# A change to a kernel

A Trainium2 kernel in raw Bass. Each change is traced through the code before it is run; then its result is given, and at the end why.

## The inputs

From the reference program:

~~~python
kernel_name = 'mk_gps_d1_gnn_r8_88e38e'
~~~

The reference program's inputs, by name, type and shape:

~~~text
x: float32 [6250, 256]
src: int32 [200000]
dst: int32 [200000]
L0_gnn_W1: float32 [256, 128]
L0_gnn_b1: float32 [128]
L0_gnn_W2: float32 [128, 1]
L0_gnn_b2: float32 [1]
L0_mix_kln_weight: float32 [8, 1, 32]
L0_mix_kln_bias: float32 [8, 1, 32]
L0_mix_vln_weight: float32 [8, 1, 32]
L0_mix_vln_bias: float32 [8, 1, 32]
L0_ffn_router_w1: float32 [256, 128]
L0_ffn_router_b1: float32 [128]
L0_ffn_router_w2: float32 [128, 6]
L0_ffn_router_b2: float32 [6]
L0_ffn_expert_w1: float32 [6, 256, 256]
L0_ffn_expert_b1: float32 [6, 256]
L0_ffn_expert_w2: float32 [6, 256, 256]
L0_ffn_expert_b2: float32 [6, 256]
L0_ffn_expert_w3: float32 [6, 256, 256]
L0_ffn_expert_b3: float32 [6, 256]
~~~

## The kernel

This version passes the check below. Parts that the changes do not touch are left out, as marked.

~~~python
from contextlib import ExitStack
import numpy as np
import concourse.bass as bass
from concourse import mybir
ALU = mybir.AluOpType
ACT = mybir.ActivationFunctionType
AX = mybir.AxisListType
F32 = mybir.dt.float32
I32 = mybir.dt.int32
U32 = mybir.dt.uint32
P = 128
NODES, DIM = 6250, 256
EDGES = 200000
HID = 128
HEADS = 8
HEAD_DIM = DIM // HEADS
EXPERTS = 6
HALVES = DIM // P
LN_EPS = 1e-5
HEAD_EPS = 1e-5
BLOCKS = -(-NODES // P)
LAST_ROWS = NODES - (BLOCKS - 1) * P
ROW = DIM + 1
LEVELS = 18
COLS = -(-EDGES // P**2) * P
HALF = 2**LEVELS // P // 2
TAIL = COLS - HALF
TURNED = 7
LAG = 2
STATS_AFTER = ((2, 0), (3, 0))
FRONT_FIRST = (1, 6)
FRONT_AT = {(8, 6): (6, 7), (9, 6): (7, 9), (10, 6): (9, 10), (11, 10): (10, 11), (11, 6): (11, 13), (12, 11): (13, 14),
            (12, 6): (14, 15), (13, 12): (15, 16), (13, 6): (16, 18), (14, 13): (18, 19), (14, 6): (19, 20), (15, 14): (20, 22)}
FRONT_END = ((15, 6), (16, 15), (16, 6))
GATED_AT = {(17, 16): (0, 24), (17, 6): (24, 49)}
MIX_AT = {(18, 17): (0, 5), (18, 6): (5, 8)}
MIX_AFTER = {2: 8, 8: 9, 14: 10, 20: 11, 26: 12}
MIX_FIRST = 8
MIX_TILES = 4
MIX_BATCHES = -(-BLOCKS // MIX_TILES)
Y_SLOTS = 4
LOAD_ROWS = 125
LOAD_COLS = EDGES // LOAD_ROWS
DST_BITS = 13
DST_MASK = 2**DST_BITS - 1
BLOCK_SHIFT = DST_BITS + 7
KEY_BASE = 0x38000000
PAD_KEY = float(np.array([KEY_BASE | (BLOCKS * P) << DST_BITS], np.int32).view(np.float32)[0])
CHUNKS = -(-EDGES // P)
TILES = COLS // P
GROUP = 16
GROUPS_PER_BLOCK = 2
STEPS_PER_BLOCK = GROUP * GROUPS_PER_BLOCK
STEPS = STEPS_PER_BLOCK * BLOCKS
assert STEPS >= CHUNKS
SHARED = 2
SHARED_AT = BLOCKS + 1
CUT_ROUNDS = -(-(CHUNKS + BLOCKS - 1) // STEPS_PER_BLOCK)
CUT_STEPS = CUT_ROUNDS * STEPS_PER_BLOCK
assert COLS >= CUT_STEPS + STEPS_PER_BLOCK and COLS >= STEPS + STEPS_PER_BLOCK
PLACES = 8
SUM_BANKS = 4
assert STEPS_PER_BLOCK % SUM_BANKS == 0
BANK = 512
PICKS = 3
RUNS = ((0, 4), (4, 8), (8, 12), (12, GROUP))
NORM_PIECES = 10
def pieces(first, second, third, **others):
    places = dict(first=first, second=second, third=third, add=[at + 1 for at in third], **others)
    assert first[-1] < places["move"] and places["begin"] < min(places["add"][0], places["norm"] + 4)
    assert max(places["add"][-1], places["share"] + 1) <= places["spread"] < STEPS_PER_BLOCK
    return places
BESIDE = pieces([5 * e for e in range(EXPERTS)], [5 * e + 2 for e in range(EXPERTS)], [5 * e + 4 for e in range(EXPERTS)],
                gates=1, bias=2, begin=3, norm=6, root=12, turn=18, router=20, logits=22, peak=24, probs=26, top=27, index=28,
                share=29, move=30, spread=31)
ALONE = pieces([0, 1, 4, 8, 12, 16], [2, 5, 9, 13, 17, 20], [6, 10, 14, 18, 21, 23],
               gates=0, bias=1, begin=2, norm=0, root=7, turn=10, router=12, logits=14, peak=16, probs=18, top=19, index=20,
               share=21, move=17, spread=24)
def splits(level):
    return level not in (TURNED, LEVELS - 1, LEVELS)
def exchanges_before(level, bit):
    return level * (level - 1) // 2 + level - 1 - bit
def has_lone(bit, half):
    return distance(bit) >= P and bit >= TURNED and half == (bit < LEVELS - 1)
def stored_pairs(bit, half):
    if half == 0:
        return 0, HALF
    return HALF, COLS if bit < TURNED or distance(bit) < P else HALF + TAIL // (2 * P) * 2 * P
def instructions(level, bit, half):
    if bit == LEVELS - 1:
        return 2 if half == 0 else 1
    both_signs = bit == level - 1 and splits(level) and not (half == 1 and 4 * distance(bit) > TAIL and bit >= TURNED)
    return (4 if both_signs else 2) + has_lone(bit, half)
def instructions_before(level, bit, half):
    return sum(instructions(k, b, half) for k in range(1, level + 1) for b in range(k) if k < level or b > bit)
def turns_before(level, bit):
    if level <= TURNED:
        return 0
    return 2 * (level - TURNED - 1) + (2 if bit < TURNED else 1)
def is_after_turn(level, bit):
    return level > TURNED and bit in (level - 1, TURNED - 1)
def distance(bit):
    return 2**bit if bit < TURNED else 2 ** (bit - TURNED)
assert HALF // 2 < TAIL < HALF // 2 + 2 * P
def gps_layer(nc, a, out, y_table, kept_keys):
    with ExitStack() as ctx:
        def sb(name, shape, dt=F32):
            return ctx.enter_context(nc.sbuf_tensor(name, shape, dt))
        def sem(name):
            return ctx.enter_context(nc.semaphore(name))
# ... lines 111 to 122 left out
        N_FIELDS = 6
# ... lines 124 to 141 left out
        gathered = gath_mem[:, 0:GROUP * ROW].rearrange("p (s n) -> p s n", s=GROUP)
        onehot = sort_mem[:, :].rearrange("p (s n) -> p s n", s=STEPS_PER_BLOCK)
        used = [0]
        def early(n):
            at = used[0]
            used[0] += n
            assert used[0] <= (SHARED_AT + SHARED) * ROW
            return acc_mem[:, at:at + n]
        def slots(t, n=2):
            return t.rearrange("p (s n) -> p s n", s=n)
# ... lines 152 to 165 left out
        def after(n):
            at = late[0]
            late[0] += n
            assert late[0] <= HALVES * BLOCKS * P
            return feat_mem[:, at:at + n]
# ... lines 171 to 193 left out
        step_idx = sb("step_idx", [P, STEPS_PER_BLOCK], U32)
        front_at = [2 * COLS]
        def in_front(n):
            at = front_at[0]
            front_at[0] += n
            assert front_at[0] <= GROUP * ROW
            return gath_mem[:, at:at + n]
# ... lines 201 to 209 left out
        exp_sum, top, top_i, top_f, top_w = after(2), after(8), after(8).bitcast(U32), after(2), after(4)
        gate_1, gate_2, gates = (after(EXPERTS) for _ in range(3))
        probs = sb("probs", [P, 8])
        counts = after(8)[0:BLOCKS, :]
        turned = ctx.enter_context(nc.psum_tensor("turned", [P, 4 * BANK], F32))
        front = ctx.enter_context(nc.psum_tensor("front", [P, 4 * BANK], F32))
        def bank(i):
            return front[:, i * BANK:(i + 1) * BANK]
# ... lines 218 to 251 left out
        S = {name: sem(name) for name in names}
# ... lines 253 to 257 left out
        rows_in = [sem(f"rows_in{i}") for i in range(GROUP)]
        N_CONSTS = 16
        SPREAD_LINKS = 3
        N_SMALL = 13
        N_MIX_LOADS = 6
        FULL = BLOCKS - 1
        PAIRS = FULL // 2
        TABLE_PARTS = ((0, P), (P, HALF), (HALF, COLS))
        X_PARTS = ((0, 21), (21, BLOCKS))
        N_NORM, N_ROUTE = 8, 10
        FFN_LINKS = N_NORM + N_ROUTE
        def sides(t, bit, half):
            if bit == LEVELS - 1:
                return t[:, 0:TAIL].unsqueeze(1), t[:, HALF:COLS].unsqueeze(1)
            if bit == LEVELS - 2 and half == 1:
                return t[:, HALF:HALF + TAIL - HALF // 2].unsqueeze(1), t[:, HALF + HALF // 2:COLS].unsqueeze(1)
            at, to = stored_pairs(bit, half)
            pairs = t[:, at:to].rearrange("p (g t d) -> p g t d", t=2, d=distance(bit))
            return pairs[:, :, 0, :], pairs[:, :, 1, :]
        def lone(t, bit):
            if bit == LEVELS - 1:
                return t[:, TAIL:HALF]
            if bit == LEVELS - 2:
                return t[:, HALF + TAIL - HALF // 2:HALF + HALF // 2]
            return t[:, stored_pairs(bit, 1)[1]:COLS]
        ordered = keys[exchanges_before(LEVELS + 1, LEVELS) % 2]
# ... lines 284 to 286 left out
        def _(sp):
# ... lines 288 to 292 left out
            sp.wait_ge(S["x_zeroed"], 1)
            sp.dma_start(base[0:LAST_ROWS, FULL, :], a["x"][FULL * P:NODES, :]).then_inc(x_loaded[1], 16)
            sp.dma_start(gnn_w1[:, :, :], a["L0_gnn_W1"].rearrange("(h p) n -> p h n", p=P)).then_inc(S["small_loaded"], 16)
            sp.dma_start(gnn_b1[:, :], a["L0_gnn_b1"].rearrange("(p o) -> p o", o=1)).then_inc(S["small_loaded"], 16)
# ... lines 297 to 303 left out
            with nc.allow_non_contiguous_dma(reason="biases and head weights with the feature on the partition, once"):
                for bias, name in ((b1, "L0_ffn_expert_b1"), (b2, "L0_ffn_expert_b2")):
                    for h in range(HALVES):
                        sp.dma_start(bias[:, :, h], a[name][:, h * P:(h + 1) * P].rearrange("e p -> p e")).then_inc(S["small_loaded"], 16)
                for t, name in ((k_col_w, "kln_weight"), (k_col_b, "kln_bias")):
                    for h in range(HALVES):
# ... lines 310 to 314 left out
            with sp.Fori(0, FULL // Y_SLOTS) as i:
                for s in range(Y_SLOTS):
                    sp.wait_ge(S["y_ready"], Y_SLOTS * i + s + 1)
                    sp.dma_start(y_table[bass.ds((Y_SLOTS * i + s) * P, P), :], y_out[:, s, :]).then_inc(y_stored[s], 16)
            sp.wait_ge(S["y_ready"], BLOCKS)
            sp.dma_start(y_table[FULL * P:BLOCKS * P, :], y_out[:, 0, :]).then_inc(y_stored[0], 16)
            for half in range(2):
                sp.wait_ge(sorted_half[half], instructions_before(LEVELS, -1, half))
# ... lines 323 to 327 left out
            def store_all(first):
                with sp.Fori(0, FULL) as b:
                    sp.wait_ge(S["ey_added"], 1 + EXPERTS * (first + b + 1))
                    sp.dma_start(out[bass.ds(b * P, P), :], y_acc).then_inc(S["row_stored"], 16)
                sp.wait_ge(S["ey_added"], 1 + EXPERTS * (first + BLOCKS))
                sp.dma_start(out[FULL * P:NODES, :], y_acc[0:LAST_ROWS, :]).then_inc(S["row_stored"], 16)
                sp.wait_ge(S["row_stored"], 1 + 16 * (first + BLOCKS))
            store_all(0)
            sp.wait_ge(S["flag_ready"], 1)
            sp.wait_ge(S["kept_stored"], 16)
            with sp.If(sp.value_load(late_flag[:, :], min_val=0, max_val=1)):
                sp.wait_ge(S["onehot_ready"], STEPS + GROUP)
                sp.wait_ge(S["sum_ps"], STEPS + STEPS_PER_BLOCK)
                sp.dma_start(ordered, kept_keys).then_inc(S["kept_loaded"], 16)
                store_all(BLOCKS)
        @block.gpsimd
        def _(pool):
            nc.gpsimd.memset(base[:, FULL, :], 0.0).then_inc(S["x_zeroed"], 1)
            nc.gpsimd.iota(row_no[:, :], pattern=[[0, 1]], base=0, channel_multiplier=1).then_inc(S["consts"], 1)
            nc.gpsimd.iota(bound[:, :], pattern=[[1, BLOCKS + 1]], base=0, channel_multiplier=0).then_inc(S["consts"], 1)
# ... lines 348 to 353 left out
            nc.gpsimd.memset(ones[:, :], 1.0).then_inc(S["consts"], 1)
            nc.gpsimd.memset(probs[:, :], -1.0).then_inc(S["consts"], 1)
            nc.gpsimd.memset(minus_half[:, :], -0.5).then_inc(S["consts"], 1)
            nc.gpsimd.memset(minus_one[:, :], -1.0).then_inc(S["consts"], 1)
# ... lines 358 to 382 left out
            nc.gpsimd.tensor_tensor(centre[:, :], centre[:, :], ident[:, :], ALU.add).then_inc(S["consts"], 1)
            pool.nop().then_inc(S["zed_ready"], 1)
            for part, (at, to) in enumerate(X_PARTS):
                mean, variance, scale, shift = x_mean_var[:, at:to, 0], x_mean_var[:, at:to, 1], x_rstd[:, at:to], x_bias[:, at:to]
# ... lines 387 to 440 left out
            pool.wait_ge(S["pool_step"], n + 7 + 3 * HALVES)
            nc.gpsimd.tensor_tensor(kv_a, kv_a, same_head[:, :].unsqueeze(1).broadcast_to([P, HALVES, P]),
                                    ALU.mult).then_inc(S["pool_step"], 1)
            pool.wait_ge(S["pool_step"], n + 8 + 3 * HALVES)
            nc.gpsimd.tensor_scalar(kv_a, kv_a, 1.0 / NODES, None, ALU.mult).then_inc(S["pool_step"], 1)
            pool.wait_ge(S["pool_step"], n + 9 + 3 * HALVES)
            nc.gpsimd.tensor_tensor(kv[:, :, :], kv_a, ident[:, :].unsqueeze(1).broadcast_to([P, HALVES, P]),
                                    ALU.add).then_inc(S["kv_final"], 1)
            pool.wait_ge(S["kv_final"], 1)
            for s in range(Y_SLOTS):
                pool.wait_ge(y_stored[s], 16 * (FULL // Y_SLOTS + (s == 0)))
            nc.gpsimd.memset(acc_mem[:, :], 0.0).then_inc(S["acc_zeroed"], 1)
            def gather_round(i, staged_before):
                for g in range(GROUPS_PER_BLOCK):
                    pool.wait_ge(S["idx_staged"], GROUPS_PER_BLOCK * i + g + 1 + staged_before)
                    for start, end in RUNS:
                        pool.wait_ge(S["sum_ps"], STEPS_PER_BLOCK * i + g * GROUP + end + STEPS_PER_BLOCK - GROUP)
                        pool.nop().then_inc(S["slot_free"], 1)
                        for slot in range(start, end):
                            j = g * GROUP + slot
                            nc.gpsimd.indirect_dma_start(
                                out=gathered[:, slot, :], out_offset=None, in_=y_table,
                                in_offset=bass.IndirectOffsetOnAxis(ap=step_idx[:, j:j + 1], axis=0)).then_inc(rows_in[slot], 16)
            with nc.gpsimd.Fori(0, BLOCKS) as i:
                gather_round(i, 0)
            pool.wait_ge(S["flag_ready"], 1)
            with nc.gpsimd.If(pool.value_load(late_flag[:, :], min_val=0, max_val=1)):
                pool.wait_ge(S["sum_added"], SUM_BANKS + STEPS)
                pool.wait_ge(S["kept_loaded"], 16)
                nc.gpsimd.iota(step_no, pattern=[[1, CUT_STEPS]], base=0, channel_multiplier=0,
                               allow_small_or_imprecise_dtypes=True).then_inc(S["cut_consts"], 1)
                nc.gpsimd.memset(neg_block, -float(P)).then_inc(S["cut_consts"], 1)
                nc.gpsimd.memset(acc_w, float(ROW)).then_inc(S["cut_consts"], 1)
                pool.wait_ge(S["counts_ps"], 1)
                nc.gpsimd.memset(acc_mem[:, :], 0.0).then_inc(S["acc_zeroed"], 1)
                with nc.gpsimd.Fori(0, CUT_ROUNDS) as i:
                    gather_round(i + BLOCKS, 1)
        @block.scalar
        def _(act):
            act.nop().then_inc(S["h1_ready"], HALVES)
            act.nop().then_inc(S["h2_ready"], HALVES)
            act.wait_ge(S["small_loaded"], 16 * N_SMALL)
            act.wait_ge(x_loaded[0], 16)
            act.wait_ge(S["x_norm"], 1)
            def norm(u, tiles):
                act.wait_ge(S["xT_ps"], u)
                for s in range(tiles):
                    act.wait_ge(S["x_norm"], 1)
                    nc.scalar.activation(xs[:, s, :], base[:, 2 * u + s, :], ACT.Identity, bias=x_bias[:, bass.ds(2 * u + s, 1)],
                                         scale=x_rstd[:, bass.ds(2 * u + s, 1)]).then_inc(S["xs_ready"], 1)
            def keep_turned(u, tiles):
                act.wait_ge(S["xT_ps"], u + 1)
                act.wait_ge(S["dev_ps"], u)
                act.wait_ge(S["xT_filed"], u)
                nc.scalar.activation(xsT[:, :, 0:tiles * P], ps_xT[:, :, 0:tiles * P], ACT.Copy).then_inc(S["xT_ready"], 1)
            def file_turned(u, tiles):
                act.wait_ge(S["xT_ready"], u + 1)
                act.wait_ge(S["x_norm"], 1)
                nc.scalar.activation(xnT[:, :, bass.ds(2 * P * u, tiles * P)], xsT[:, :, 0:tiles * P], ACT.Copy).then_inc(S["xT_filed"], 1)
            def front_round(u):
                tiles, next_tiles, far_tiles = (2 if not isinstance(u, int) or u + k < PAIRS else 1 for k in range(3))
# ... lines 502 to 504 left out
                act.wait_ge(S["hid_ps"], u + 1)
                nc.scalar.activation(hid[:, 0:tiles * P], ps_hid[:, 0:tiles * P], ACT.Relu, bias=gnn_b1[:, 0:1]).then_inc(S["hid_ready"], 1)
                following = not isinstance(u, int) or u + 1 <= PAIRS
                if following:
# ... lines 509 to 527 left out
            def finish_front():
                act.wait_ge(S["z_summed"], 1 + PAIRS + 1)
                nc.scalar.activation(kv_a, ps_z[:, :, 0:P], ACT.Copy).then_inc(S["z_copied"], 1)
                nc.scalar.activation(z_sum, ps_z[:, :, P], ACT.Copy).then_inc(S["z_copied"], 1)
                nc.scalar.activation(gate, ps_logit, ACT.Sigmoid, bias=gnn_b2[:, 0:1]).then_inc(S["gate_ready"], 1)
                act.wait_ge(S["z_row_ps"], HALVES)
                nc.scalar.activation(z_row, ps_z_row, ACT.Copy).then_inc(S["z_row_ready"], 1)
            def gated(t):
                s = t % Y_SLOTS
                act.wait_ge(S["y_params"], 2)
                if t >= Y_SLOTS:
                    act.wait_ge(y_stored[s], 16 * (t // Y_SLOTS))
                nc.scalar.activation(y_out[:, s, 0:DIM], base[:, t, :], ACT.Identity, bias=y_bias[:, t:t + 1], scale=y_scale[:, t:t + 1])
                nc.scalar.activation(y_out[:, s, DIM:ROW], gate[:, t:t + 1], ACT.Copy).then_inc(S["y_ready"], 1)
            def keep_mixed(batch):
                at, to = batch * MIX_TILES, min(batch * MIX_TILES + MIX_TILES, BLOCKS)
                act.wait_ge(S["mix_ps"], batch + 1)
                act.wait_ge(S["y_ready"], to)
                nc.scalar.activation(base[:, at:to, :], ps_mix[batch % 2][:, 0:to - at, :], ACT.Copy).then_inc(S["mix_done"], 1)
            def copy_upper(level, bit):
                into = keys[exchanges_before(level, bit) % 2]
                for half in range(2):
                    act.wait_ge(half_turned[half], turns_before(level, bit))
                    if bit == LEVELS - 1 and half == 0:
                        act.nop().then_inc(upper_copied[0], 1)
                    else:
                        nc.scalar.activation(sides(into, bit, half)[1], sides(turned, bit, half)[1], ACT.Copy).then_inc(upper_copied[half], 1)
# ... lines 555 to 568 left out
            def keep_rel(part):
                at, to = TABLE_PARTS[part]
                act.wait_ge(S["fields_ready"], 2 * part + 2)
                nc.scalar.activation(step_rel[:, at:to], step_rel[:, at:to].bitcast(I32), ACT.Copy).then_inc(S["rel_ready"], 1)
            def stage(i, t, g):
                at = slice(g * GROUP, (g + 1) * GROUP)
                act.wait_ge(S["sum_ps"], STEPS_PER_BLOCK * i + GROUP * (g + 1))
                nc.scalar.activation(step_idx[:, at], step_dst[:, bass.ds(STEPS_PER_BLOCK * t + GROUP * g, GROUP)],
                                     ACT.Copy).then_inc(S["idx_staged"], 1)
            def relu(m, slot, ps_done, ps, sb_t, bias, ready):
                act.wait_ge(ps_done, m + 1)
                for h in range(HALVES):
                    nc.scalar.activation(sb_t[:, slot % 2, h, :], ps[:, h, :], ACT.Relu, bias=bias[:, slot, h:h + 1]).then_inc(ready, 1)
            def act_round(i, t, n, steps, experts, lead, mixing=False):
                places = BESIDE if steps else ALONE
                for j in range(STEPS_PER_BLOCK):
# ... lines 585 to 599 left out
                    if lead and j == places["root"]:
                        act.wait_ge(S["x2_var"], n + 2)
                        nc.scalar.activation(rstd[:, 1:2], mean_var[:, 1:2], ACT.Sqrt, bias=ln_eps[:, 0:1]).then_inc(S["x2_std"], 1)
                    if lead and j == places["turn"]:
                        act.wait_ge(S["x2T_ps"], n + 2)
                        nc.scalar.activation(next_T, ps_x2T, ACT.Copy).then_inc(S["x2T_ready"], 1)
                    if lead and j == places["router"]:
                        act.wait_ge(S["router_ps"], n + 2)
                        nc.scalar.activation(router_hid, ps_router, ACT.Relu, bias=router_b1[:, 0:1]).then_inc(S["router_ready"], 1)
                    if lead and j == places["peak"]:
                        act.wait_ge(S["logit_max_ready"], n + 2)
# ... lines 611 to 650 left out
        def _(pe):
            pe.nop().then_inc(S["z_summed"], 1)
            pe.nop().then_inc(S["sum_ps"], STEPS_PER_BLOCK)
            pe.wait_ge(S["consts"], N_CONSTS)
            pe.wait_ge(S["small_loaded"], 16 * N_SMALL)
            pe.wait_ge(S["z_zeroed"], 1)
            def turn_rows(u, tiles):
                pe.wait_ge(S["xs_ready"], 2 * u + tiles)
                pe.wait_ge(S["xT_ready"], u)
                for s in range(tiles):
                    for h in range(HALVES):
                        last = nc.tensor.transpose(ps_xT[:, h, s * P:(s + 1) * P], xs[:, s, h * P:(h + 1) * P], ident[:, :])
                last.then_inc(S["xT_ps"], 1)
            def sum_z(u, tiles):
                pe.wait_ge(S["zed_ready"], 1 + u + 1)
                for s in range(tiles):
                    for h in range(HALVES):
                        part = zed[:, HALVES * s + h, :]
                        last = nc.tensor.matmul(ps_z[:, h, :], part[:, 0:P], part, start=False, stop=False, skip_group_check=True)
                last.then_inc(S["z_summed"], 1)
# ... lines 671 to 705 left out
            def finish_front():
                sum_z(PAIRS, 1)
                pe.wait_ge(S["diag_ready"], HALVES)
                for h in range(HALVES):
                    nc.tensor.matmul(ps_z_row[:, h, :], ones[:, :], diag_sum[:, h, :], start=True, stop=True).then_inc(S["z_row_ps"], 1)
            def mix(batch):
                if batch == 0:
                    pe.wait_ge(S["kv_final"], 1)
                if batch >= 2:
                    pe.wait_ge(S["mix_done"], batch - 1)
                for t in range(batch * MIX_TILES, min(batch * MIX_TILES + MIX_TILES, BLOCKS)):
                    sums = ps_mix[batch % 2][:, t % MIX_TILES, :]
                    nc.tensor.matmul(sums, ident[:, :], base[:, t, :], start=True, stop=False)
                    for h in range(HALVES):
                        last = nc.tensor.matmul(sums[:, h * P:(h + 1) * P], xnT[:, h, t * P:(t + 1) * P], kv[:, h, :],
                                                start=False, stop=(h == 1))
                last.then_inc(S["mix_ps"], 1)
            def turn(level, bit):
                held = keys[exchanges_before(level, bit) % 2]
                for half in range(2):
                    pe.wait_ge(sorted_half[half], instructions_before(level, bit, half))
                    for at in range(half * HALF, COLS if half else HALF, P):
                        last = nc.tensor.transpose(turned[:, at:at + P], held[:, at:at + P], ident[:, :])
                    last.then_inc(half_turned[half], 1)
# ... lines 730 to 741 left out
            for half in range(2):
                pe.wait_ge(sorted_half[half], instructions_before(LEVELS, -1, half))
                for at in range(half * HALF, COLS if half else HALF, P):
                    last = nc.tensor.transpose(turned[:, at:at + P], ordered[:, at:at + P], ident[:, :])
                last.then_inc(S["sorted_turned"], 1)
            pe.wait_ge(S["mix_done"], MIX_FIRST)
            pe.wait_ge(S["place_ready"], 1)
            for c in range(TILES):
                last = nc.tensor.matmul(front[0:1, c * P:c * P + P], place[:, c:c + 1], ident[:, :], start=True, stop=True)
            last.then_inc(S["places_ps"], 1)
            pe.wait_ge(S["fields_ready"], 2 * len(TABLE_PARTS))
            pe.wait_ge(S["marks_ready"], 2)
            nc.tensor.matmul(ps_row_sums, ones[:, :], row_sums, start=True, stop=True).then_inc(S["marks_ps"], 1)
            def step(i, j, marked_before):
                slot, group = j % GROUP, j // GROUP
                for start, end in RUNS:
                    if slot == start:
                        pe.wait_ge(S["onehot_ready"], STEPS_PER_BLOCK * i + group * GROUP + end + marked_before)
                pe.wait_ge(S["sum_added"], STEPS_PER_BLOCK * i + j + 1)
                pe.wait_ge(rows_in[slot], 16 * (GROUPS_PER_BLOCK * i + group + 1))
                nc.tensor.matmul(ps_sum[j % SUM_BANKS], onehot[:, j, :], gathered[:, slot, :], start=True,
                                 stop=True).then_inc(S["sum_ps"], 1)
            def first_layer(n, e):
                m = EXPERTS * n + e
                pe.wait_ge(S["h1_ready"], HALVES * m + HALVES)
                if e == 0:
                    pe.wait_ge(S["this_ready"], n + 1)
                for o in range(HALVES):
                    for h in range(HALVES):
                        last = nc.tensor.matmul(ps_h1[:, o, :], w1[:, e, h, o * P:(o + 1) * P], this_T[:, h, :],
                                                start=(h == 0), stop=(h == 1))
                last.then_inc(S["h1_ps"], 1)
            def second_layer(m, e):
                pe.wait_ge(S["h2_ready"], HALVES * m + HALVES)
                pe.wait_ge(S["h1_ready"], HALVES * m + 2 * HALVES)
                for o in range(HALVES):
                    for h in range(HALVES):
                        last = nc.tensor.matmul(ps_h2[:, o, :], w2[:, e, h, o * P:(o + 1) * P], h1_T[:, e % 2, h, :],
                                                start=(h == 0), stop=(h == 1))
                last.then_inc(S["h2_ps"], 1)
            def third_layer(m, e):
                pe.wait_ge(S["ey_added"], m + 1)
                pe.wait_ge(S["h2_ready"], HALVES * m + 2 * HALVES)
                for h in range(HALVES):
                    last = nc.tensor.matmul(ps_y, h2_T[:, e % 2, h, :], w3[:, e, h, :], start=(h == 0), stop=(h == 1))
                last.then_inc(S["ey_ps"], 1)
            def pe_round(i, n, steps, experts, lead, mixing=False, marked_before=0):
                places = BESIDE if steps else ALONE
                for j in range(STEPS_PER_BLOCK):
                    if steps:
                        step(i, j, marked_before)
                    if mixing and j in MIX_AFTER:
                        mix(MIX_AFTER[j])
                    if experts and j == places["gates"]:
                        pe.wait_ge(S["gates_ready"], n + 1)
                        nc.tensor.transpose(ps_gates_T, gates[:, :], ident[:, :]).then_inc(S["gatesT_ps"], 1)
                    if experts and j == places["bias"]:
                        pe.wait_ge(S["gatesT_ready"], n + 1)
                        nc.tensor.matmul(ps_b3, gates_T, b3[:, :], start=True, stop=True).then_inc(S["b3_ps"], 1)
                    if experts and j in places["first"]:
                        first_layer(n, places["first"].index(j))
                    if experts and j in places["second"]:
                        second_layer(EXPERTS * n + places["second"].index(j), places["second"].index(j))
                    if experts and j in places["third"]:
                        third_layer(EXPERTS * n + places["third"].index(j), places["third"].index(j))
                    if lead and j == places["turn"]:
                        pe.wait_ge(S["x2_norm"], n + 2)
                        pe.wait_ge(S["y_begun"], n + 1)
                        for h in range(HALVES):
                            last = nc.tensor.transpose(ps_x2T[:, h, :], xn2[:, h * P:(h + 1) * P], ident[:, :])
                        last.then_inc(S["x2T_ps"], 1)
                    if lead and j == places["router"]:
                        pe.wait_ge(S["x2T_ready"], n + 2)
                        for h in range(HALVES):
                            last = nc.tensor.matmul(ps_router, router_w1[:, h, :], next_T[:, h, :], start=(h == 0), stop=(h == 1))
                        last.then_inc(S["router_ps"], 1)
                    if lead and j == places["logits"]:
                        pe.wait_ge(S["router_ready"], n + 2)
                        nc.tensor.matmul(ps_l, router_hid, router_w2[:, :], start=True, stop=False)
                        nc.tensor.matmul(ps_l, ones[0:1, :], router_b2[:, :], start=False, stop=True).then_inc(S["logits_ps"], 1)
            pe.wait_ge(S["places_ready"], 1)
            pe.wait_ge(S["flag_step"], 7)
            pe_round(0, -2, True, False, False, mixing=True)
            pe.wait_ge(S["mix_done"], MIX_BATCHES)
            pe_round(1, -1, True, False, True)
            pe.wait_ge(S["weights_loaded"], 16 * 3 * EXPERTS)
            with nc.tensor.Fori(2, BLOCKS) as i:
                pe_round(i, i - 2, True, True, True)
            pe_round(None, BLOCKS - 2, False, True, True)
            pe_round(None, BLOCKS - 1, False, True, False)
            pe.wait_ge(S["flag_ready"], 1)
            with nc.tensor.If(pe.value_load(late_flag[:, :], min_val=0, max_val=1)):
                pe.wait_ge(S["sum_added"], SUM_BANKS + STEPS)
                pe.wait_ge(S["ey_added"], 1 + EXPERTS * BLOCKS)
                pe.wait_ge(S["below_ready"], 4)
                for n, (which, at) in enumerate(((0, 0), (0, 1), (1, 1))):
                    last = nc.tensor.matmul(ps_counts[:, n:n + 1], below[:, which, at:at + BLOCKS], ones[:, 0:1], start=True, stop=True)
                last.then_inc(S["counts_ps"], 1)
                pe.wait_ge(S["counts_ready"], 2)
                nc.tensor.matmul(ps_end, upto[:, :], counts[:, 4:5], start=True, stop=True).then_inc(S["ends_ps"], 1)
                pe.wait_ge(S["past_ready"], 2)
# ... lines 843 to 871 left out
        def _(dve):
            dve.nop().then_inc(S["sum_added"], SUM_BANKS)
            dve.nop().then_inc(S["ey_added"], 1)
            dve.nop().then_inc(S["row_stored"], 1)
            nc.vector.memset(bank(3), 0.0).then_inc(S["z_zeroed"], 1)
            nc.vector.memset(keys[1], PAD_KEY).then_inc(S["key_step"], 1)
# ... lines 878 to 894 left out
            def statistics(part):
                at, to = X_PARTS[part]
                dve.wait_ge(x_loaded[part], 16 * (part + 1))
                dve.wait_ge(S["x_zeroed"], 1)
                per = 7
                with nc.vector.Fori(at // per, to // per) as t:
                    for k in range(per):
                        nc.vector.bn_stats(x_stats[:, per * t + k, :], base[:, per * t + k, :]).then_inc(S["x_stat"], 1)
                dve.wait_ge(S["x_stat"], to)
                for t in range(at, to):
                    nc.vector.bn_aggr(x_mean_var[:, t, :], x_stats[:, t, :]).then_inc(S["x_stats_ready"], 1)
            def exchange(level, bit, half):
# ... lines 907 to 925 left out
                else:
                    runs = lower.shape[1]
                    for r in range(min(runs, len(negated))):
# ... lines 929 to 931 left out
                        for t in range(2):
                            nc.vector.scalar_tensor_tensor(outs[t][:, pick_runs, :], pair[1 - n], -1.0, pair[n], ALU.mult,
                                                           ops[t]).then_inc(sorted_half[t if both else half], 1)
                if has_lone(bit, half):
                    if first and level >= LEVELS - 1:
# ... lines 937 to 950 left out
            def fields(part):
                at, to = TABLE_PARTS[part]
                dve.wait_ge(S["sorted_turned"], 1 if to <= HALF else 2)
                bits = turned[:, at:to].bitcast(I32)
                nc.vector.tensor_scalar(step_dst[:, at:to].bitcast(I32), bits, DST_MASK, None, ALU.bitwise_and).then_inc(S["fields_ready"], 1)
                nc.vector.tensor_scalar(step_rel[:, at:to].bitcast(I32), bits, DST_BITS, P - 1, ALU.logical_shift_right,
                                        ALU.bitwise_and).then_inc(S["fields_ready"], 1)
# ... lines 958 to 998 left out
            def check_chunks():
# ... lines 1000 to 1011 left out
                nc.vector.tensor_reduce(unfit[:, 2 * BLOCKS + 1:2 * BLOCKS + 2], unfit[:, 0:2 * BLOCKS + 1], AX.X, ALU.max).then_inc(S["flag_step"], 1)
                dve.wait_ge(S["flag_step"], 8)
                nc.vector.tensor_scalar(late_flag[:, :], unfit[:, 2 * BLOCKS + 1:2 * BLOCKS + 2], 1.0, None, ALU.min).then_inc(S["flag_ready"], 1)
                dve.wait_ge(S["flag_ready"], 1)
            def mark(first, step, at, count):
                dve.wait_ge(S["sum_ps"], first + count)
                nc.vector.tensor_tensor(onehot[:, at:at + count, :], lane[:, :].unsqueeze(1).broadcast_to([P, count, P]),
                                        step_rel[:, bass.ds(step, count)].unsqueeze(2).broadcast_to([P, count, P]),
                                        ALU.is_equal).then_inc(S["onehot_ready"], count)
            place_regs = [dve.alloc_register(f"place{slot}") for slot in range(PLACES)]
            def load_places(t, j):
                dve.load(place_regs, step_acc[0:1, bass.ds(STEPS_PER_BLOCK * t + j, PLACES)])
            def add_sums(i, j):
                at = STEPS_PER_BLOCK * i + j
                to = dve.snap(place_regs[j % PLACES], min_val=0, max_val=(SHARED_AT + SHARED - 1) * ROW)
                sums = acc_mem[:, bass.ds(to, ROW)]
                dve.wait_ge(S["sum_added"], at + SUM_BANKS)
                dve.wait_ge(S["sum_ps"], at + 1 + STEPS_PER_BLOCK)
                nc.vector.tensor_tensor(sums, sums, ps_sum[j % SUM_BANKS], ALU.add).then_inc(S["sum_added"], 1)
            def shared_sums(b):
                return acc_mem[:, bass.ds(SHARED_AT * ROW + ROW * (b & (SHARED - 1)), ROW)]
            def normalise(n, b, steps, piece):
                links = FFN_LINKS * n + piece + 1
                own = acc_mem[:, bass.ds(ROW * b, ROW)]
                if piece == 0:
                    dve.wait_ge(S["sum_added"], SUM_BANKS + steps)
                    nc.vector.scalar_tensor_tensor(own, shared_sums(b + 1), is_later[:, bass.ds(b, 1)], own, ALU.mult, ALU.add).then_inc(S["ffn_step"], 1)
                    dve.wait_ge(S["ffn_step"], links)
                    dve.nop().then_inc(S["ffn_pass"], 1)
                if piece == 1:
                    dve.wait_ge(S["sum_added"], SUM_BANKS + steps)
                    dve.nop().then_inc(S["ffn_pass"], 1)
                    nc.vector.tensor_copy(shared_sums(b + 1), is_later[:, 0:1].broadcast_to([P, ROW])).then_inc(S["ffn_step"], 1)
                    nc.vector.scalar_tensor_tensor(own, shared_sums(b), is_earlier[:, bass.ds(b, 1)], own, ALU.mult, ALU.add).then_inc(S["ffn_step"], 1)
                    dve.wait_ge(S["ffn_step"], links + 1)
                    dve.nop().then_inc(S["ffn_pass"], 1)
                if piece == 2:
                    dve.wait_ge(S["sum_added"], SUM_BANKS + steps)
                    nc.vector.tensor_scalar(den[:, 0:1], acc_mem[:, bass.ds(ROW * b + DIM, 1)], 1e-12, None, ALU.max).then_inc(S["ffn_step"], 1)
                    dve.wait_ge(S["ffn_step"], links + 1)
                    dve.nop().then_inc(S["ffn_pass"], 1)
                if piece == 3:
                    nc.vector.reciprocal(den[:, 1:2], den[:, 0:1]).then_inc(S["ffn_step"], 1)
                if piece == 4:
                    dve.wait_ge(S["ffn_step"], links)
                    dve.wait_ge(S["sum_added"], SUM_BANKS + steps)
                    nc.vector.scalar_tensor_tensor(x2, acc_mem[:, bass.ds(ROW * b, DIM)], den[:, 1:2], base[:, b, :], ALU.mult,
                                                   ALU.add).then_inc(S["ffn_step"], 1)
                    dve.wait_ge(S["ffn_step"], links + 1)
                    dve.nop().then_inc(S["ffn_pass"], 1)
                if piece == 5:
                    nc.vector.bn_stats(stats[:, :], x2).then_inc(S["ffn_step"], 1)
                if piece == 6:
                    dve.wait_ge(S["ffn_step"], links)
                    dve.nop().then_inc(S["ffn_pass"], 1)
                    nc.vector.bn_aggr(mean_var[:, :], stats[:, :]).then_inc(S["x2_var"], 1)
                if piece == 8:
# ... lines 1069 to 1073 left out
            def route(n, j, places):
# ... lines 1075 to 1078 left out
                if j == places["probs"]:
                    dve.wait_ge(S["exp_ready"], n + 1)
                    nc.vector.reciprocal(exp_sum[:, 1:2], exp_sum[:, 0:1]).then_inc(S["ffn_step"], 1)
                    dve.wait_ge(S["ffn_step"], links + 1)
                    nc.vector.tensor_scalar(probs[:, 0:EXPERTS], exp_l[:, :], exp_sum[:, 1:2], None, ALU.mult).then_inc(S["ffn_step"], 1)
                if j == places["top"]:
                    dve.wait_ge(S["ffn_step"], links + 2)
                    dve.nop().then_inc(S["ffn_pass"], 1)
                    nc.vector.max(top[:, :], probs[:, :]).then_inc(S["ffn_step"], 1)
                    dve.wait_ge(S["ffn_step"], links + 3)
                    nc.vector.tensor_tensor(top_w[:, 0:1], top[:, 1:2], top[:, 0:1], ALU.subtract).then_inc(S["top_diff_ready"], 1)
                    nc.vector.max_index(top_i[:, :], top[:, :], probs[:, :]).then_inc(S["ffn_step"], 1)
                if j == places["index"]:
                    dve.wait_ge(S["ffn_step"], links + 4)
# ... lines 1093 to 1097 left out
                    nc.vector.reciprocal(top_w[:, 3:4], top_w[:, 2:3]).then_inc(S["ffn_step"], 1)
                if j == places["share"] + 1:
                    dve.wait_ge(S["ffn_step"], links + 7)
                    nc.vector.tensor_tensor(top_w[:, 0:1], top_w[:, 1:2], top_w[:, 3:4], ALU.mult).then_inc(S["ffn_step"], 1)
                if j == places["spread"]:
                    dve.wait_ge(S["ffn_step"], links + 8)
                    nc.vector.tensor_scalar(gate_1[:, :], lane[:, 0:EXPERTS], top_f[:, 0:1], top_w[:, 3:4], ALU.is_equal,
                                            ALU.mult).then_inc(S["ffn_step"], 1)
                    nc.vector.tensor_scalar(gate_2[:, :], lane[:, 0:EXPERTS], top_f[:, 1:2], top_w[:, 0:1], ALU.is_equal,
                                            ALU.mult).then_inc(S["ffn_step"], 1)
                    dve.wait_ge(S["ffn_step"], links + N_ROUTE)
                    nc.vector.tensor_tensor(gates[:, :], gate_1[:, :], gate_2[:, :], ALU.add).then_inc(S["gates_ready"], 1)
            def dve_round(i, t, n, block_at, steps, experts, lead, all_steps=STEPS):
                places = BESIDE if steps else ALONE
                for j in range(STEPS_PER_BLOCK):
                    if steps:
                        for start, end in RUNS:
                            if j % GROUP == start + 1:
                                ahead = j - 1 + GROUP
                                mark(STEPS_PER_BLOCK * i + ahead, STEPS_PER_BLOCK * t + ahead, ahead % STEPS_PER_BLOCK, end - start)
                        if j % PLACES == 0:
                            load_places(t, j)
                        add_sums(i, j)
                    if experts and j == places["begin"]:
                        dve.wait_ge(S["row_stored"], 1 + 16 * n)
                        dve.wait_ge(S["b3_ps"], n + 1)
                        nc.vector.tensor_tensor(y_acc, x2, ps_b3, ALU.add).then_inc(S["y_begun"], 1)
                        dve.wait_ge(S["y_begun"], n + 1)
                    if experts and j in places["add"]:
                        e = places["add"].index(j)
                        m = EXPERTS * n + e
                        dve.wait_ge(S["ey_added"], m + 1)
                        dve.wait_ge(S["ey_ps"], m + 1)
                        nc.vector.scalar_tensor_tensor(y_acc, ps_y, gates[:, e:e + 1], y_acc, ALU.mult, ALU.add).then_inc(S["ey_added"], 1)
                    if lead and places["norm"] <= j < places["norm"] + NORM_PIECES:
                        normalise(n + 1, block_at, STEPS_PER_BLOCK * i + j + 1 if steps else all_steps, j - places["norm"])
                    if lead:
                        route(n + 1, j, places)
            dve.wait_ge(S["rel_ready"], 1)
            dve.wait_ge(S["kept_stored"], 16)
            dve.wait_ge(S["marks_ready"], 2)
            mark(0, 0, 0, GROUP)
            check_chunks()
            dve.wait_ge(S["rel_ready"], len(TABLE_PARTS))
            dve.wait_ge(S["places_ready"], 1)
            dve.wait_ge(S["acc_zeroed"], 1)
            dve_round(0, 0, -2, None, True, False, False)
            dve.wait_ge(S["mix_done"], MIX_BATCHES)
            dve_round(1, 1, -1, 0, True, False, True)
            with nc.vector.Fori(2, BLOCKS) as i:
                dve_round(i, i, i - 2, i - 1, True, True, True)
            dve_round(None, None, BLOCKS - 2, FULL, False, True, True)
            dve_round(None, None, BLOCKS - 1, None, False, True, False)
            with nc.vector.If(dve.value_load(late_flag[:, :], min_val=0, max_val=1)):
                dve.wait_ge(S["kept_loaded"], 16)
                dve.wait_ge(S["sum_ps"], STEPS + STEPS_PER_BLOCK)
                bits = ordered[:, 0:COLS].bitcast(I32)
                nc.vector.tensor_scalar(dst_of_edge.bitcast(I32), bits, DST_MASK, None, ALU.bitwise_and).then_inc(S["cut_fields_ready"], 1)
                nc.vector.tensor_scalar(src_of_edge.bitcast(I32), bits, DST_BITS, DST_MASK, ALU.logical_shift_right,
                                        ALU.bitwise_and).then_inc(S["cut_fields_ready"], 1)
                ends = ordered.rearrange("p (c n) -> p c n", n=P)
                limits = bound[:, :].bitcast(F32).unsqueeze(2).broadcast_to([P, BLOCKS + 1, TILES])
                for n, lane_of in enumerate((P - 1, 0)):
                    keys_at = ends[:, :, lane_of].unsqueeze(1).broadcast_to([P, BLOCKS + 1, TILES])
# ... lines 1162 to 1205 left out
INPUTS = ["x", "src", "dst", "L0_gnn_W1", "L0_gnn_b1", "L0_gnn_W2", "L0_gnn_b2", "L0_mix_kln_weight", "L0_mix_kln_bias",
          "L0_mix_vln_weight", "L0_mix_vln_bias", "L0_ffn_router_w1", "L0_ffn_router_b1", "L0_ffn_router_w2", "L0_ffn_router_b2",
          "L0_ffn_expert_w1", "L0_ffn_expert_b1", "L0_ffn_expert_w2", "L0_ffn_expert_b2", "L0_ffn_expert_w3", "L0_ffn_expert_b3"]
def kernel(**inputs):
# ... lines 1210 to 1213 left out
    for name in INPUTS:
        arrays[f"in_{name}"] = np.ascontiguousarray(inputs[name])
        shape, dt = arrays[f"in_{name}"].shape, mybir.dt.from_np(arrays[f"in_{name}"].dtype)
        aps[name] = nc.dram_tensor(f"in_{name}", shape, dt, kind="ExternalInput").ap()
    out = nc.dram_tensor("out_rows", (NODES, DIM), F32, kind="ExternalOutput").ap()
    y_table = nc.dram_tensor("gated_rows", (BLOCKS * P, ROW), F32, kind="Internal").ap()
    kept_keys = nc.dram_tensor("kept_keys", (P, COLS), F32, kind="Internal").ap()
# ... lines 1221 to 1224 left out
~~~

## The check

Each version is built for the chip and then run in the instruction-level simulator with its race detector on. The run must end, and the outputs must be finite and agree with the reference within bounds. A version can fail by a data race, a semaphore race, a deadlock, NaN or inf, wrong values, a read of memory that it has not written, or a refusal by the build. The simulator fills memory that was never written with NaN and refuses most reads of bytes that still belong to an earlier tile.

## Change 1, to the kernel above

~~~diff
--- before.py
+++ after.py
@@ -52,7 +52,8 @@
 GROUPS_PER_BLOCK = 2
 STEPS_PER_BLOCK = GROUP * GROUPS_PER_BLOCK
 STEPS = STEPS_PER_BLOCK * BLOCKS
-assert STEPS >= CHUNKS
+LAST_STEPS = STEPS_PER_BLOCK - (STEPS - CHUNKS)
+assert 0 < LAST_STEPS <= STEPS_PER_BLOCK
 SHARED = 2
 SHARED_AT = BLOCKS + 1
 CUT_ROUNDS = -(-(CHUNKS + BLOCKS - 1) // STEPS_PER_BLOCK)
@@ -74,7 +75,7 @@
                 gates=1, bias=2, begin=3, norm=6, root=12, turn=18, router=20, logits=22, peak=24, probs=26, top=27, index=28,
                 share=29, move=30, spread=31)
 ALONE = pieces([0, 1, 4, 8, 12, 16], [2, 5, 9, 13, 17, 20], [6, 10, 14, 18, 21, 23],
-               gates=0, bias=1, begin=2, norm=0, root=7, turn=10, router=12, logits=14, peak=16, probs=18, top=19, index=20,
+               gates=2, bias=3, begin=5, norm=2, root=9, turn=12, router=14, logits=15, peak=16, probs=18, top=19, index=20,
                share=21, move=17, spread=24)
 def splits(level):
     return level not in (TURNED, LEVELS - 1, LEVELS)
@@ -450,7 +451,7 @@
             for s in range(Y_SLOTS):
                 pool.wait_ge(y_stored[s], 16 * (FULL // Y_SLOTS + (s == 0)))
             nc.gpsimd.memset(acc_mem[:, :], 0.0).then_inc(S["acc_zeroed"], 1)
-            def gather_round(i, staged_before):
+            def gather_round(i, staged_before, steps=STEPS_PER_BLOCK):
                 for g in range(GROUPS_PER_BLOCK):
                     pool.wait_ge(S["idx_staged"], GROUPS_PER_BLOCK * i + g + 1 + staged_before)
                     for start, end in RUNS:
@@ -458,11 +459,13 @@
                         pool.nop().then_inc(S["slot_free"], 1)
                         for slot in range(start, end):
                             j = g * GROUP + slot
-                            nc.gpsimd.indirect_dma_start(
-                                out=gathered[:, slot, :], out_offset=None, in_=y_table,
-                                in_offset=bass.IndirectOffsetOnAxis(ap=step_idx[:, j:j + 1], axis=0)).then_inc(rows_in[slot], 16)
-            with nc.gpsimd.Fori(0, BLOCKS) as i:
+                            if j < steps:
+                                nc.gpsimd.indirect_dma_start(
+                                    out=gathered[:, slot, :], out_offset=None, in_=y_table,
+                                    in_offset=bass.IndirectOffsetOnAxis(ap=step_idx[:, j:j + 1], axis=0)).then_inc(rows_in[slot], 16)
+            with nc.gpsimd.Fori(0, FULL) as i:
                 gather_round(i, 0)
+            gather_round(FULL, 0, LAST_STEPS)
             pool.wait_ge(S["flag_ready"], 1)
             with nc.gpsimd.If(pool.value_load(late_flag[:, :], min_val=0, max_val=1)):
                 pool.wait_ge(S["sum_added"], SUM_BANKS + STEPS)
@@ -752,13 +755,18 @@
             pe.wait_ge(S["fields_ready"], 2 * len(TABLE_PARTS))
             pe.wait_ge(S["marks_ready"], 2)
             nc.tensor.matmul(ps_row_sums, ones[:, :], row_sums, start=True, stop=True).then_inc(S["marks_ps"], 1)
-            def step(i, j, marked_before):
+            def step(i, j, marked_before, steps):
+                if j >= steps:
+                    pe.wait_ge(S["sum_ps"], STEPS_PER_BLOCK * (i + 1) + j)
+                    pe.nop().then_inc(S["sum_ps"], 1)
+                    return
                 slot, group = j % GROUP, j // GROUP
                 for start, end in RUNS:
                     if slot == start:
                         pe.wait_ge(S["onehot_ready"], STEPS_PER_BLOCK * i + group * GROUP + end + marked_before)
                 pe.wait_ge(S["sum_added"], STEPS_PER_BLOCK * i + j + 1)
-                pe.wait_ge(rows_in[slot], 16 * (GROUPS_PER_BLOCK * i + group + 1))
+                missing = sum(k % GROUP == slot for k in range(LAST_STEPS, STEPS_PER_BLOCK)) if marked_before else 0
+                pe.wait_ge(rows_in[slot], 16 * (GROUPS_PER_BLOCK * i + group + 1 - missing))
                 nc.tensor.matmul(ps_sum[j % SUM_BANKS], onehot[:, j, :], gathered[:, slot, :], start=True,
                                  stop=True).then_inc(S["sum_ps"], 1)
             def first_layer(n, e):
@@ -785,11 +793,11 @@
                 for h in range(HALVES):
                     last = nc.tensor.matmul(ps_y, h2_T[:, e % 2, h, :], w3[:, e, h, :], start=(h == 0), stop=(h == 1))
                 last.then_inc(S["ey_ps"], 1)
-            def pe_round(i, n, steps, experts, lead, mixing=False, marked_before=0):
+            def pe_round(i, n, steps, experts, lead, mixing=False, marked_before=0, here=STEPS_PER_BLOCK):
                 places = BESIDE if steps else ALONE
                 for j in range(STEPS_PER_BLOCK):
                     if steps:
-                        step(i, j, marked_before)
+                        step(i, j, marked_before, here)
                     if mixing and j in MIX_AFTER:
                         mix(MIX_AFTER[j])
                     if experts and j == places["gates"]:
@@ -825,8 +833,9 @@
             pe.wait_ge(S["mix_done"], MIX_BATCHES)
             pe_round(1, -1, True, False, True)
             pe.wait_ge(S["weights_loaded"], 16 * 3 * EXPERTS)
-            with nc.tensor.Fori(2, BLOCKS) as i:
+            with nc.tensor.Fori(2, FULL) as i:
                 pe_round(i, i - 2, True, True, True)
+            pe_round(FULL, FULL - 2, True, True, True, here=LAST_STEPS)
             pe_round(None, BLOCKS - 2, False, True, True)
             pe_round(None, BLOCKS - 1, False, True, False)
             pe.wait_ge(S["flag_ready"], 1)
@@ -1021,7 +1030,11 @@
             place_regs = [dve.alloc_register(f"place{slot}") for slot in range(PLACES)]
             def load_places(t, j):
                 dve.load(place_regs, step_acc[0:1, bass.ds(STEPS_PER_BLOCK * t + j, PLACES)])
-            def add_sums(i, j):
+            def add_sums(i, j, steps):
+                if j >= steps:
+                    dve.wait_ge(S["sum_added"], STEPS_PER_BLOCK * i + j + SUM_BANKS)
+                    dve.nop().then_inc(S["sum_added"], 1)
+                    return
                 at = STEPS_PER_BLOCK * i + j
                 to = dve.snap(place_regs[j % PLACES], min_val=0, max_val=(SHARED_AT + SHARED - 1) * ROW)
                 sums = acc_mem[:, bass.ds(to, ROW)]
@@ -1107,7 +1120,7 @@
                                             ALU.mult).then_inc(S["ffn_step"], 1)
                     dve.wait_ge(S["ffn_step"], links + N_ROUTE)
                     nc.vector.tensor_tensor(gates[:, :], gate_1[:, :], gate_2[:, :], ALU.add).then_inc(S["gates_ready"], 1)
-            def dve_round(i, t, n, block_at, steps, experts, lead, all_steps=STEPS):
+            def dve_round(i, t, n, block_at, steps, experts, lead, all_steps=STEPS, here=STEPS_PER_BLOCK):
                 places = BESIDE if steps else ALONE
                 for j in range(STEPS_PER_BLOCK):
                     if steps:
@@ -1117,7 +1130,7 @@
                                 mark(STEPS_PER_BLOCK * i + ahead, STEPS_PER_BLOCK * t + ahead, ahead % STEPS_PER_BLOCK, end - start)
                         if j % PLACES == 0:
                             load_places(t, j)
-                        add_sums(i, j)
+                        add_sums(i, j, here)
                     if experts and j == places["begin"]:
                         dve.wait_ge(S["row_stored"], 1 + 16 * n)
                         dve.wait_ge(S["b3_ps"], n + 1)
@@ -1144,8 +1157,9 @@
             dve_round(0, 0, -2, None, True, False, False)
             dve.wait_ge(S["mix_done"], MIX_BATCHES)
             dve_round(1, 1, -1, 0, True, False, True)
-            with nc.vector.Fori(2, BLOCKS) as i:
+            with nc.vector.Fori(2, FULL) as i:
                 dve_round(i, i, i - 2, i - 1, True, True, True)
+            dve_round(FULL, FULL, FULL - 2, FULL - 1, True, True, True, here=LAST_STEPS)
             dve_round(None, None, BLOCKS - 2, FULL, False, True, True)
             dve_round(None, None, BLOCKS - 1, None, False, True, False)
             with nc.vector.If(dve.value_load(late_flag[:, :], min_val=0, max_val=1)):
~~~

### Trace

1. Hunks in order.
 - Constants: `LAST_STEPS` and a new assert replace the old assert.
 - `ALONE`: gates, bias, begin, norm, root, turn, router and logits move.
 - Pool: `gather_round` gains `steps`; the loop ends at `FULL`, and a static round 48 with `LAST_STEPS` follows (`step_idx`, `gathered`, `rows_in`).
 - PE: `step` gains a nop branch on `sum_ps`; the `rows_in` wait gains `missing`; `pe_round` gains `here`; round 48 is peeled.
 - DVE: `add_sums` gains a nop branch on `sum_added`; `dve_round` gains `here`; round 48 is peeled.

2. Constants. BLOCKS = 49, FULL = 48, STEPS = 1568, CHUNKS = 1563, so LAST_STEPS = 32 - 5 = 27, and `assert 0 < LAST_STEPS <= 32` holds. COLS = 13 * 128 = 1664. The steps dropped are 1563 to 1567. Chunk 1562 covers sorted edges 199936 to 200063, so it still holds the last 64 real edges and is kept. The chunks dropped hold only `PAD_KEY`.

3. Do the dropped pad chunks feed a real row? `PAD_KEY` names block 49, while output blocks are 0 to 48. `SHARED_AT` is 50, so accumulator slot 49 lies between the real blocks and the shared pair. The chunk crossing blocks 48 and 49 is 1562, which still runs. The line that computes each place is left out, but a chunk wholly in block 49 has no part in block 48. No real sum loses anything.

4. PE counting at round 48. `sum_ps` starts at 32. After step j = 26 it is 32 + 1536 + 27 = 1595. At j = 27 the branch waits `STEPS_PER_BLOCK * (i + 1) + j` = 1568 + 27 = 1595 and the nop makes 1596. At j = 31 the wait is 1599 and the result 1600 = STEPS + 32. Could the nop overtake a matmul in flight? The Trainium skill's PSUM page warns that a nop does not wait for completion, but the full-count wait of 1595 needs matmul 26's own increment. Each value has one possible set of increments, so the semaphore is clean.

5. DVE counting. `sum_added` starts at 4. After add 26 of round 48 it is 4 + 1536 + 27 = 1567. At j = 27 the wait is 1536 + 27 + 4 = 1567; the last nop reaches 1572 = SUM_BANKS + STEPS. `normalise` with `all_steps` waits for 1572, and within round 48 piece j waits for 1536 + j + 1 + 4, which the add at j has issued. Add 26 itself waited for `sum_ps` >= 1562 + 1 + 32 = 1595, so 1572 still implies that every real matmul has ended.

6. Pool in the static round. For g = 1, slots 0 to 10 issue for j = 16 to 26; slots 11 to 15 issue nothing. The largest wait is 1536 + 16 + 16 + 16 = 1584, below the 1595 that real matmuls reach, so no wait depends on the nops. PE for j = 26 waits `rows_in[10]` >= 16 * 98; slot 10 received two DMAs in each of 49 rounds, 98 in all. Slots 11 to 15 end at 97, and PE's last wait on them is 97 at group 0. No DMA is left unconsumed.

7. The conditional path. Its PE call is left out, though `marked_before` exists for it, and the wait list uses STEPS + GROUP. At cut round 49, group 0, slot 11 expects 16 * (98 + 1 - 1) = 16 * 98, which equals 97 + 1 DMAs. Slot 10 expects 99 and receives 98 + 1. For k in 27..31 the residues are 11..15, one each. The correction is exact when a nonzero `marked_before` is passed.

8. Does dropping PE's `onehot_ready` wait expose onehot tiles 28 to 31? Mark at j = 13 writes them and no matmul now reads them. The late writers in that storage on Pool and DVE wait for `kept_loaded`, which the late `ordered` DMA raises, and before that DMA SP itself waits `onehot_ready` >= STEPS + GROUP. That is the count of all marks, so the bytes are ordered. Marks at j = 17..29 write tiles 0..15 and wait at most for `sum_ps` 1584, meaning steps below 1552 are done; tiles 0..15 of round 48 are steps 1536..1551. Covered. The columns read go up to 1583, inside 1664.

9. `step_idx` columns 27 to 31 are staged and never gathered. A later stage of that group waits for `sum_ps` at 1600, reached only after gather 26. That gather follows the same `idx_staged` increment as the unused columns. Ordered.

10. `ALONE` asserts: 16 < 17; begin 5 < min(7, 2 + 4 = 6); max(24, 22) <= 24 < 32. They hold. Pieces of `normalise` run at j = 2..11. Root 9 is norm + 7 as before, turn 12 is norm + 10 as before. Begin at 5 reads `x2` before piece 4 overwrites it at 6, and DVE waits `y_begun` >= n + 1 between them.

11. Could the move make a cycle? DVE begin at 5 needs `b3_ps` from PE 3, which needs `gatesT_ready` after PE 2. PE turn at 12 needs `y_begun` from DVE 5 and `x2_norm` from about DVE 11. PE router 14 needs ACT turn 12; PE logits 15 needs ACT router 14; peak 16 follows. PE third(0) at 6 precedes DVE add at 7. Every printed edge runs forward in j, or from PE to its consumer. Parts of `act_round` and `route` are left out, so their inner order is not settled.

12. PSUM banks under the new order. Second layer 0 now follows the gates transpose at j = 2 without the `gatesT_ready` wait between them. A clash would need `ps_gates_T` and `ps_h2` in one bank, and the bank map is left out. The printed waits suggest one serial bank for gates, b3, x2T, router and logits: gatesT_ready, then y_begun before turn, then x2T_ready, router_ready. In `BESIDE`, second 0 at 2 can run beside begin's read of `ps_b3`, so `ps_h2` is already apart from b3. This is a residual risk, not a finding.

13. Peeling. Rounds 0 and 1 already pass Python ints through the same helpers, and `bass.ds` and `b & (SHARED - 1)` accept them. `Fori(2, FULL)` then index 48 gives n = 46 and block 47, matching the old last trip. ACT keeps its own loop with unchanged counts. Callers of `step` and `add_sums` printed all pass the new argument.

14. Forecast: no fault follows from the printed lines. The riskiest new point is the nop's increment of `sum_ps` past the skipped steps, which could overtake a matmul in flight; it is closed by `pe.wait_ge(S["sum_ps"], STEPS_PER_BLOCK * (i + 1) + j)`. What remains is the unseen bank map and the unseen ACT order under the moved `ALONE` places. A pass is expected.

Verdict before the run: it passes the check (chance of passing: 85 in 100).

### Result

The version passed the check.

## Why change 1 passed

A near version failed with a semaphore race:

~~~text
SemaphoreRace: PE (I-4189) increments semaphore 169:sum_ps from 1595 to 1596 and is not ordered after DVE (I-9495)'s wait for it >= 1592, which can be met by PE (I-4169) (incremented it to 1592) and also by this update: on hardware the wait may pass after either.
~~~

From that version to this one:

~~~diff
--- before.py
+++ after.py
@@ -758,4 +758,5 @@
             def step(i, j, marked_before, steps):
                 if j >= steps:
+                    pe.wait_ge(S["sum_ps"], STEPS_PER_BLOCK * (i + 1) + j)
                     pe.nop().then_inc(S["sum_ps"], 1)
                     return
@@ -1032,4 +1033,5 @@
             def add_sums(i, j, steps):
                 if j >= steps:
+                    dve.wait_ge(S["sum_added"], STEPS_PER_BLOCK * i + j + SUM_BANKS)
                     dve.nop().then_inc(S["sum_added"], 1)
                     return
~~~

The easiest place to break is the tail of round 48. `LAST_STEPS` is 27, so for j = 27 to 31 PE runs no matmul into `ps_sum`, yet `sum_ps` must still reach 1600. The count is made up by `pe.nop().then_inc(S["sum_ps"], 1)`.

In the near version that nop stood bare. DVE's wait for 1592 is likely the one in `add_sums` at j = 23: at = 1559, and `at + 1 + STEPS_PER_BLOCK` = 1592. It is meant to follow the matmul of j = 23. The message states the rule: the wait "can be met by PE (I-4169) ... and also by this update". The PSUM page gives the hardware ground: a nop waits only for earlier instructions to be dispatched. If 1591 had been reached, an early nop could make 1592, and DVE could add `ps_sum[3]` before its matmul ended.

Here `pe.wait_ge(S["sum_ps"], STEPS_PER_BLOCK * (i + 1) + j)` asks for 1568 + 27 = 1595 at the first nop. That is 32 + 1536 + 27, so it needs all 27 real matmuls of the round. The later nops wait for 1596 to 1599 in turn.

DVE's nops get the same guard: at j = 27 the wait is for 1567, which needs add 26. The message names only the PE side. No run of a version lacking only the DVE wait is shown.

The trace in hindsight. The forecast was right. Step 4 decided it: it asked whether the nop could overtake a matmul in flight and closed that with the full-count wait of 1595. Step 5 did the same for `sum_added` at 1567 and 1572.

Step 3 rested on the unseen place computation, step 8 on the unseen link between the late writes and the `onehot` storage, steps 11 and 13 on unseen ACT code, and step 12 on a guessed bank map. The result settles for this run that the moved `ALONE` places bring no deadlock and no reported bank conflict, and that the dropped pad steps leave the values within bounds. Whether the conditional path of step 7 was taken is not shown, and nothing here settles the chip.

To carry over. When skipped matmuls are replaced by nops that keep a semaphore's count, check that each nop is ordered after the increments that a consumer's wait counts, for example by first waiting for the exact full count before it, or after that wait itself. Otherwise its increment can meet a consumer's wait meant for a matmul still in flight.
